# A change to a kernel

A Trainium2 kernel in raw Bass. Each change is traced through the code before it is run; then its result is given, and at the end why.

## The inputs

From the reference program:

~~~python
kernel_name = 'mk_recurrent_d2_jaxref_r8_5f2796'
~~~

The reference program's inputs, by name, type and shape:

~~~text
L0_attn_x: float32 [8, 512, 128]
L0_attn_down_w: float32 [128, 64]
L0_attn_down_b: float32 [64]
L0_attn_up_w: float32 [64, 128]
L0_attn_up_b: float32 [128]
L0_attn_norm1_w: float32 [64]
L0_attn_norm2_w: float32 [128]
L0_attn_qkv1_w: float32 [32, 96]
L0_attn_qkv1_b: float32 [96]
L0_attn_proj1_w: float32 [32, 32]
L0_attn_proj1_b: float32 [32]
L0_attn_rpb1: float32 [19, 8]
L0_attn_qkv2_w: float32 [32, 96]
L0_attn_qkv2_b: float32 [96]
L0_attn_proj2_w: float32 [32, 32]
L0_attn_proj2_b: float32 [32]
L0_attn_rpb2: float32 [39, 8]
L0_attn_ffn_w1: float32 [128, 256]
L0_attn_ffn_b1: float32 [256]
L0_attn_ffn_w2: float32 [256, 128]
L0_attn_ffn_b2: float32 [128]
L0_ffn_gate_w: float32 [8, 128]
L0_ffn_gate_b: float32 [8]
L0_ffn_w1: float32 [8, 256, 128]
L0_ffn_b1: float32 [8, 256]
L0_ffn_w3: float32 [8, 256, 128]
L0_ffn_b3: float32 [8, 256]
L0_ffn_w2: float32 [8, 128, 128]
L0_ffn_b2: float32 [8, 128]
L0_ffn_sw1: float32 [256, 128]
L0_ffn_sb1: float32 [256]
L0_ffn_sw3: float32 [256, 128]
L0_ffn_sb3: float32 [256]
L0_ffn_sw2: float32 [128, 128]
L0_ffn_sb2: float32 [128]
L1_attn_wq: float32 [128, 128]
L1_attn_wk: float32 [128, 128]
L1_attn_wv: float32 [128, 128]
L1_attn_wo: float32 [128, 128]
L1_attn_pope_bias: float32 [16, 8]
L1_ffn_ln_weight: float32 [128]
L1_ffn_router_w: float32 [128, 8]
L1_ffn_w1: float32 [8, 128, 352]
L1_ffn_w3: float32 [8, 128, 352]
L1_ffn_w2: float32 [8, 352, 128]
~~~

## The kernel

This version passes the check below. Parts that the changes do not touch are left out, as marked.

~~~python
from contextlib import ExitStack
import numpy as np
import concourse.bass as bass
from concourse import mybir
F32 = mybir.dt.float32
F32R = mybir.dt.float32r
ALU = mybir.AluOpType
ACT = mybir.ActivationFunctionType
AX = mybir.AxisListType
B, T, D = 8, 512, 128
NT = T // 128
E = 8
WIN = (10, 20)
# ... lines 14 to 19 left out
CHUNK_AT = {2: (0, 3), 3: (3, 7), 4: (7, 10)}
S_AT = (0, NWIN[0] * WIN[0] ** 2)
S_W = S_AT[1] + NWIN[1] * WIN[1] ** 2
H1, HD1 = 16, 8
# ... lines 24 to 49 stand in the diff
        def sb(name, shape, dt=F32):
            return ctx.enter_context(nc.sbuf_tensor(name, shape, dt))
        sem = {n: ctx.enter_context(nc.semaphore(n)) for n in " ".join(COUNTED.values()).split()}
        numbers = sorted(s.num for s in sem.values())
        counted = range(numbers[0], numbers[-1] + 1)
        assert len(counted) == len(numbers)
# ... lines 56 to 65 left out
        stacked, max_stacked, arrived = sem["stacked"], sem["max_stacked"], sem["arrived"]
        stored = ctx.enter_context(nc.semaphore("stored"))
        IDENT = sb("IDENT", [128, 128])
        HEADSUM = sb("HEADSUM", [128, 128])
        REV = sb("REV", [128, E])
# ... lines 71 to 94 left out
        SB0D = sb("SB0D", [128, 128])
# ... lines 96 to 103 left out
        W1D = sb("W1D", [128, E, NCH, 128])
# ... lines 105 to 115 left out
        SC = sb("SC", [128, 4100])
# ... lines 117 to 119 left out
        H = sb("H", [128, NT, 128])
        HT = sb("HT", [128, T])
        G = sb("G", [128, 2, 512])
        S0 = sb("S0", [128, NT, 128])
        RT = sb("RT", [128, 8, NT, E])
        RS = sb("RS", [128, 6, NT])
        CW = sb("CW", [128, NT, E])
        UL = sb("UL", [128, 2, 2, 512])
        TH = sb("TH", [128, 2, 512])
        A4 = sb("A4", [128, 4, 512])
        ACC = sb("ACC", [128, NT, 128])
        XRH = sb("XRH", [128, T], F32R)
# ... lines 132 to 155 stand in the diff
            eng.wait_ge(released, i + 1)
        block = ctx.enter_context(nc.Block())
        @block.sync
        def _(sp):
            x_t = A["x"].rearrange("(b t p) d -> b p t d", b=B, t=NT)
            y_t = A["y"].rearrange("(b t p) d -> b p t d", b=B, t=NT)
            sp.sem_inc(stored, 16)
            sp.dma_start(XIN[:], x_t[0]).then_inc(x_loaded, 16)
            n = [0]
            def small(dst, src):
                sp.dma_start(dst, src).then_inc(small_loaded, 16)
                n[0] += 1
            small(IDENT[:], A["ident"])
# ... lines 169 to 177 left out
            for r in range(2):
                small(WQKV[32 * r:32 * r + 32, r, :], A[f"qkv{r + 1}_w"])
                small(PROJB[32 * r:32 * r + 32, :], A[f"proj{r + 1}_b"])
                for g in range(4):
                    rows = slice(32 * g, 32 * g + 32)
                    small(QKVB[rows, r, :], A[f"qkv{r + 1}_b"])
# ... lines 184 to 210 left out
            def one_pass(i, last):
# ... lines 212 to 214 left out
                for comp in range(4):
                    if comp == 0:
                        sp.wait_ge(sem["hi"], 1)
                        sp.wait_ge(sem["lo"], 1)
                    dst = (QS, KS)[comp // 2]
                    for r, low in enumerate(((0, 0, 1), (0, 1, 0))[comp // 2]):
                        src = EF if low else EH
                        for par in range(2):
                            row = 64 * par + 16 * r + 8 * (comp % 2)
                            sp.dma_start(dst[row:row + 8, :, :].bitcast(F32),
                                         src[64 * par:64 * par + 64, comp, :]).then_inc(stacked, 16)
                sp.wait_ge(sem["m2"], 2)
# ... lines 227 to 232 left out
                sp.dma_start(y_t[i], S0[:]).then_inc(stored, 16)
# ... lines 234 to 239 left out
            sp.wait_ge(stored, 16 * (B + 1))
        @block.tensor
        def _(pe):
            def signal(ins, name):
                ins.then_inc(sem[name], 1)
            def transposes(i, src, rows, bank):
                for t in range(NT):
                    ins = pe.transpose(PS[0:rows, bank, 128 * t:128 * t + 128], src[:, t, :], IDENT[:])
                signal(ins, "tp")
            def tok_matmul(bank, width, lhs, rhs, name):
# ... lines 250 to 252 left out
                signal(ins, name)
# ... lines 254 to 258 left out
            def layer0(i):
                pe.wait_ge(sem["xn"], 1)
                transposes(i, XN, 128, 4)
                pe.wait_ge(sem["evac"], 1)
                tok_matmul(5, 64, XNT, DOWN[:], "down")
                tok_matmul(7, E, XNT, GATEW[:], "logits")
                for k in range(E + 3):
                    if k <= E:
                        for pair, ready, used in ((0, "gpair", "gused"), (1, "lpair", "lused")):
# ... lines 268 to 271 left out
                                                start=True, stop=True)
                            signal(ins, ready)
                    if k >= 2:
# ... lines 275 to 281 stand in the diff
                        for t in range(NT):
                            out = PS[:, 6, 128 * t:128 * t + 128]
                            if shared:
                                pe.matmul(out, CWT[:, 128 * t:128 * t + 128], B0D[:], start=True, stop=False)
                            ins = pe.matmul(out, AA[:, e % 2, 128 * t:128 * t + 128], W0D[:, e, :],
                                            start=not shared, stop=True)
                        signal(ins, "y")
                    attention0(i, k)
                pe.wait_ge(sem["gelu"], 2)
# ... lines 291 to 294 left out
                signal(ins, "ffn2")
            def attention0(i, k):
# ... lines 297 to 299 left out
                if k == 1:
                    pe.wait_ge(sem["evac"], 2)
# ... lines 302 to 309 left out
                    pe.wait_ge(sem["cw"], 1)
# ... lines 311 to 313 left out
                if k in CHUNK_AT:
                    for c in range(*CHUNK_AT[k]):
# ... lines 316 to 320 left out
                        else:
                            pe.wait_ge(sem["qkv_sb"], 2)
# ... lines 323 to 335 left out
                if k == 8:
                    pe.wait_ge(sem["ppT"], 1)
                    tok_matmul(5, 128, PPT, UPW[:], "up")
                if k == 9:
                    pe.wait_ge(sem["h"], 1)
                    transposes(i, H, 128, 4)
                if k == 10:
                    pe.wait_ge(sem["evac"], 3)
                    for c in range(2):
                        signal(pe.matmul(PS[:, 5 - c, :], FW1[:, 128 * c:128 * c + 128], HT[:],
                                         start=True, stop=True), "ffn1")
            def scores_for_max(i, h, half):
                n = 2 * h + half
                if n >= 2:
                    pe.wait_ge(sem["mx"], n - 1)
                rows = slice(64 * (h % 2), 64 * (h % 2) + SROWS)
                for s in range(2):
                    t = 2 * half + s
                    ins = pe.matmul(PS[:, 2 * half + s, :], QS[rows, h // 2, 128 * t:128 * t + 128],
                                    KS[rows, h // 2, :], start=True, stop=True)
                signal(ins, "mpair")
            def ff_pair(i, c):
                e, (f, m) = c // NCH, FCH[c % NCH]
                if c:
                    pe.wait_ge(sem["fused"], c)
                for s in range(2):
                    for n, (w, x) in enumerate(((W1H, XRH), (W1H, XRL), (W1L, XRH))):
                        ins = pe.matmul(PS[0:m, 4 + s, :], w[:, e, s, f:f + m], x[:], start=n == 0, stop=n == 2)
                signal(ins, "fpair")
# ... lines 365 to 371 stand in the diff
                                        A4[0:m, (NCH * e + c) % 4, 128 * t:128 * t + 128], W1D[0:m, e, c, :],
                                        start=c == 0 and t == 0, stop=c == NCH - 1 and t == NT - 1,
                                        skip_group_check=True)
                signal(ins, "y1")
            def layer1(i):
# ... lines 377 to 379 left out
                transposes(i, H, 128, 1)
                pe.wait_ge(sem["evac"], 4)
                for n in range(2):
                    signal(pe.matmul(PS[:, 2 + n, :], WATT[:, n, :], XNT[:], start=True, stop=True), "qk")
                tok_matmul(4, 128, XNT, WATT[:, 2, :], "v")
                pe.wait_ge(sem["evac"], 5)
# ... lines 386 to 435 stand in the diff
            with pe.Fori(0, B) as i:
                layer0(i)
                layer1(i)
                end_pass(pe, i)
        @block.scalar
        def _(act):
            def go(name, *a, **k):
                act.activation(*a, **k).then_inc(sem[name], 1)
            for n in range(2):
                act.wait_ge(stage_loaded, 32 * (n + 1))
                act.activation(W1H[:, 4 * n:4 * n + 4], STAGE, ACT.Copy).then_inc(setup_act, 1)
# ... lines 447 to 451 left out
            def layer0(i):
                act.wait_ge(sem["tp"], 1)
                go("evac", XNT[:], PS[:, 4, :], ACT.Copy)
                for k in range(E + 3):
                    if k <= E:
                        for s, (ready, used, done) in enumerate((("gpair", "gused", "h3g"), ("lpair", "lused", "h3l"))):
                            act.wait_ge(sem[ready], k + 1)
                            if k:
                                act.wait_ge(sem[used], k)
                            go(done, H3[:, s, :], PS[:, 2 * s + 1, :], ACT.Identity, bias=B0[:, k, 2 * s + 1:2 * s + 2])
# ... lines 462 to 469 stand in the diff
                    act.activation(XIT[:, 0:T], PS[0:64, 4, :], ACT.Copy, scale=N1W[:, 0:1])
                    go("evac", XIT[:, PADT:PADT + SHIFT[1]], PS[0:64, 4, 0:SHIFT[1]], ACT.Copy, scale=N1W[:, 0:1])
                    act.wait_ge(sem["lsub"], 1)
                    go("lexp", RT[:, 1], RT[:, 0], ACT.Exp)
                if k == 1:
                    for r in range(2):
                        act.wait_ge(sem["qkv"], r + 1)
                        for c in range(3):
                            ins = act.activation(QKV[r][:, c, :], PS[:, 5 - r, c * GRP[r]:(c + 1) * GRP[r]],
# ... lines 479 to 485 stand in the diff
                    s = SC[:, S_AT[r]:S_AT[r] + GRP[r] * WIN[r]]
                    go("wexp", s, s, ACT.Exp)
                if k == 7:
                    act.wait_ge(sem["proj"], 1)
                    go("ppT", PPT, PS[0:64, 4, :], ACT.Identity, bias=PROJB[:, 0:1])
# ... lines 491 to 493 left out
                if k == 9:
                    act.wait_ge(sem["tp"], 3)
                    go("evac", HT[:], PS[:, 4, :], ACT.Copy, scale=N2W[:, 0:1])
                if k == 10:
                    for c in range(2):
                        act.wait_ge(sem["ffn1"], c + 1)
                        go("gelu", G[:, c, :], PS[:, 5 - c, :], ACT.Gelu, bias=FB1[:, c:c + 1])
            def square_sums():
                for t in range(NT):
                    ins = act.activation(H[:, t, :], X1[:, t, :], ACT.Square, accum_out=SQ[:, t:t + 1])
                ins.then_inc(sem["sqs"], 1)
            def layer1(i):
                act.wait_ge(sem["acc"], E + 1)
                go("silu", TH[:, 0, :], ACC[:].rearrange("p t f -> p (t f)"), ACT.Tanh, scale=0.5)
                act.wait_ge(sem["xn"], 2)
                square_sums()
                act.wait_ge(sem["tp"], 4)
                go("evac", XNT[:], PS[:, 0, :], ACT.Copy)
                act.wait_ge(sem["tp"], 5)
                go("evac", HT[:], PS[:, 1, :], ACT.Copy, scale=LNW[:, 0:1])
                for n in range(2):
                    act.wait_ge(sem["qk"], n + 1)
                    go("qabs", AA[:, n, :], PS[:, 2 + n, :], ACT.Abs)
                for n in range(2):
                    act.wait_ge(sem["qabs"], n + 1)
                    go("qexp", AA[:, n, :], AA[:, n, :], ACT.Exp, scale=-1.0)
                for n in range(2):
# ... lines 521 to 541 stand in the diff
                act.wait_ge(sem["acc1"], E)
                go("silu", TH[:, 0, :], ACC[:].rearrange("p t f -> p (t f)"), ACT.Tanh, scale=0.5)
            with act.Fori(0, B) as i:
# ... lines 545 to 548 left out
        def _(pool):
            n = [0]
            def init(ins):
                n[0] += 1
                ins.then_inc(setup_pool, 1)
                pool.wait_ge(setup_pool, n[0])
            pool.memset(WQKV[:], 0.0).then_inc(zeroed, 1)
            pool.wait_ge(zeroed, 1)
            pool.memset(PROJ[:], 0.0).then_inc(zeroed, 1)
            pool.wait_ge(zeroed, 2)
            init(pool.memset(NHALF[:], -0.5))
# ... lines 560 to 566 stand in the diff
                w, s = WIN[r], SHIFT[r]
                init(pool.memset(MASK[r][96:128, 0:w - s, w - s:w], -100.0))
                init(pool.memset(MASK[r][96:128, w - s:w, 0:w - s], -100.0))
            pool.wait_ge(small_loaded, 16 * SMALL)
            for r in range(2):
                w = WIN[r]
                for q in range(w):
                    init(pool.tensor_copy(BIAS[r][:, q, :], RPB[r][:, w - 1 - q:2 * w - 1 - q]))
            assert n[0] == SETUP_P, n[0]
            pool.wait_ge(setup, SETUP_V)
            done = {}
            def go(name, ins):
                done[name] = done.get(name, 0) + 1
                ins.then_inc(sem[name], 1)
                pool.wait_ge(sem[name], done[name])
            def rsqrt(i, k, src, scale, eps):
                go("pstep", pool.tensor_scalar(VAR[:], src, scale, eps, ALU.mult, ALU.add))
                go("rstd", pool.tensor_tensor(RSTD[:], VAR[:], NHALF[:], ALU.pow))
            def layer0(i):
                pool.wait_ge(sem["stats"], 1)
                rsqrt(i, 1, MV[:, :, 1], 1.0, 1e-5)
                pool.wait_ge(sem["xn"], 1)
                go("xb", pool.tensor_tensor(X1[:], XN[:], bc(UPB[:], [128, NT, 128], 1), ALU.add))
                pool.wait_ge(sem["xi_sq"], 1)
# ... lines 591 to 602 stand in the diff
                        if k == k_sub:
                            pool.wait_ge(sem["wmax"], r + 1)
                            go("wsub", pool.tensor_tensor(s, s, bc(WM[r][:], [128, GRP[r], w], 2), ALU.subtract))
                        if k == k_pv:
# ... lines 607 to 609 left out
                            go("wpv", pool.tensor_tensor(s, s, bc(v, [128, NWIN[r], w, w], 2), ALU.mult))
                    if k == 8:
                        pool.wait_ge(sem["sqs"], 1)
                        rsqrt(i, 3, SQ[:], 1.0 / 128, 1e-6)
                    if k == 9:
                        pool.wait_ge(sem["h"], 1)
                        go("xb", pool.tensor_tensor(X1[:], X1[:], bc(FB2[:], [128, NT, 128], 1), ALU.add))
            def layer1(i):
                pool.wait_ge(sem["stats"], 2)
                rsqrt(i, 4, MV[:, :, 1], 1.0, 1e-5)
                pool.wait_ge(sem["sqs"], 2)
                rsqrt(i, 5, SQ[:], 1.0 / 128, 1e-5)
# ... lines 622 to 627 stand in the diff
                pool.wait_ge(sem["out"], 1)
                pool.wait_ge(arrived, 4)
                pool.sem_clear(counted)
                pool.sem_inc(released, 1)
        @block.vector
        def _(dve):
            count = [0]
            def go(name, ins):
                ins.then_inc(sem[name], 1)
            def step(i, ins):
                count[0] += 1
                ins.then_inc(sem["step"], 1)
                dve.wait_ge(sem["step"], count[0])
            n = [0]
            def init(ins):
                n[0] += 1
                ins.then_inc(setup, 1)
                dve.wait_ge(setup, n[0])
            for half in range(2):
                dve.wait_ge(setup_act, half + 1)
                hi = W1H[:, 4 * half:4 * half + 4]
                init(dve.tensor_tensor(W1L[:, 4 * half:4 * half + 4], STAGE, hi.bitcast(F32), ALU.subtract))
                if half == 0:
                    init(dve.memset(PB[:, 5:6], 0.0))
            dve.wait_ge(small_loaded, 16 * SMALL)
            pi = float(np.pi)
            init(dve.tensor_scalar(PB[:, 0:1], POPEB[:], 0.0, -2.0 * pi, ALU.min, ALU.max))
            init(dve.tensor_scalar(PB[:, 1:2], PB[:, 0:1], pi, 0.5, ALU.add, ALU.mult))
            init(dve.scalar_tensor_tensor(PB[:, 2:3], PB[:, 1:2], -1.0, PB[:, 1:2], ALU.mult, ALU.min))
            init(dve.tensor_scalar(PB[:, 2:3], PB[:, 2:3], pi / 2, None, ALU.add))
            assert n[0] == SETUP_H
            dve.wait_ge(setup_act, SETUP_A)
            init(dve.scalar_tensor_tensor(PB[:, 0:1], PB[:, 3:4], 2.0, PB[:, 4:5], ALU.mult, ALU.mult))
            init(dve.scalar_tensor_tensor(PB[:, 1:2], PB[:, 3:4], 2.0, PB[:, 3:4], ALU.mult, ALU.mult))
            init(dve.tensor_scalar(PB[:, 1:2], PB[:, 1:2], 1.0, None, ALU.subtract))
            init(dve.tensor_scalar(PB[:, 2:3], PB[:, 0:1], -1.0, None, ALU.mult))
            for m, (first, second) in enumerate(((0, 0), (1, 2))):
                init(dve.tensor_scalar(TRIG[:, 2 + m, :], TRIG[:, m, :], PB[:, 1:2], None, ALU.mult))
                init(dve.scalar_tensor_tensor(TRIG[:, 2 + m, :], TRIG[:, 1 - m, :], PB[:, second:second + 1],
                                              TRIG[:, 2 + m, :], ALU.mult, ALU.add))
            init(dve.tensor_scalar(QKVB[:, :, 0:1], QKVB[:, :, 0:1], 0.5, None, ALU.mult))
            assert n[0] == SETUP_V, n[0]
            dve.wait_ge(setup_pool, SETUP_P)
            dve.wait_ge(moe_loaded, 16 * 5)
            def layernorm(i, k, src, dst):
                for t in range(NT):
                    ins = dve.bn_stats(STAT[:, t, :], src[:, t, :])
                step(i, ins)
# ... lines 676 to 678 left out
                dve.wait_ge(sem["stats"], k)
                dve.wait_ge(sem["rstd"], 3 * k - 2)
                for t in range(NT):
# ... lines 682 to 693 stand in the diff
                step(i, dve.tensor_tensor(RT[:, 1], RT[:, 1], bc(RS[:, 2], s4, 2), ALU.mult))
                key = 1
                if biased:
                    key = 2
                    step(i, dve.tensor_tensor(RT[:, 2], RT[:, 1], bc(GATEB[:], s4, 1), ALU.add))
                for pick in range(2):
                    hot = RT[:, 3 + pick]
                    step(i, dve.tensor_reduce(RS[:, 3], RT[:, key], AX.X, ALU.max))
                    step(i, dve.tensor_tensor(hot, RT[:, key], bc(RS[:, 3], s4, 2), ALU.is_equal))
                    step(i, dve.tensor_tensor(hot, hot, bc(REV[:], s4, 1), ALU.mult))
                    step(i, dve.tensor_reduce(RS[:, 3], hot, AX.X, ALU.max))
                    step(i, dve.tensor_tensor(hot, hot, bc(RS[:, 3], s4, 2), ALU.is_equal))
                    if pick == 0:
# ... lines 707 to 713 stand in the diff
                layernorm(i, 1, XIN, XN)
                for k in range(E + 3):
                    if k <= E:
                        for s, (pair, h3, used) in enumerate((("gpair", "h3g", "gused"), ("lpair", "h3l", "lused"))):
                            dve.wait_ge(sem[pair], k + 1)
                            dve.wait_ge(sem[h3], k + 1)
                            if k >= 2:
# ... lines 721 to 749 stand in the diff
                step(i, dve.scalar_tensor_tensor(ACC[:], ACC[:], 0.5, S0[:], ALU.mult, ALU.mult))
                go("layer0", dve.tensor_tensor(XA[:], ACC[:], XIN[:], ALU.add))
                dve.wait_ge(sem["layer0"], 1)
            def attention0(i, k):
                if k == 0:
                    dve.wait_ge(sem["down"], 1)
                    step(i, dve.tensor_tensor(XI[:], ntok(PS[:, 5, 0:256]), bc(DOWNB[:], [128, NT, 64], 1), ALU.add))
                    step(i, dve.tensor_tensor(H[:, :, 0:64], XI[:], XI[:], ALU.mult))
# ... lines 758 to 764 stand in the diff
                        dve.wait_ge(sem["qkv_sb"], 2)
                    for c in range(first, last + 2):
                        if c < last:
# ... lines 768 to 770 left out
                            if c >= 2:
                                dve.wait_ge(sem["S"], c - 1)
                            dst = G[:, c % 2, 0:m * WIN[r] ** 2].rearrange("p (w q k) -> p w q k", w=m, q=WIN[r])
                            go("prod", dve.tensor_tensor(dst, bc(q, full, 3), bc(kk, full, 2), ALU.mult))
                        if c - 2 >= first:
                            r, w, m = CHUNKS[c - 2]
                            a = WIN[r] ** 2
                            dve.wait_ge(sem["S"], c - 1)
                            dst = SC[:, S_AT[r] + w * a:S_AT[r] + (w + m) * a].rearrange("p (w a) -> p w a", w=m)
                            src = PS[:, 4 + c % 2, 0:m * a].rearrange("p (w a) -> p w a", w=m)
                            bias = BIAS[r][:].rearrange("p q k -> p (q k)")
                            go("S_sb", dve.tensor_tensor(dst, src, bc(bias, [128, m, a], 1), ALU.add))
                            dve.wait_ge(sem["S_sb"], c - 1)
                if k in (2, 4):
                    r = k // 2 - 1
                    w, lastw = WIN[r], (PADT // WIN[r] - 1) % NWIN[r]
                    s = SC[96:128, S_AT[r] + lastw * w * w:S_AT[r] + (lastw + 1) * w * w]
                    step(i, dve.tensor_tensor(s, s, MASK[r][96:128].rearrange("p q k -> p (q k)"), ALU.add))
                    s = SC[:, S_AT[r]:S_AT[r] + GRP[r] * w].rearrange("p (n k) -> p n k", k=w)
                    go("wmax", dve.tensor_reduce(WM[r][:], s, AX.X, ALU.max))
                if k in (4, 6):
                    r = k // 2 - 2
                    s = SC[:, S_AT[r]:S_AT[r] + GRP[r] * WIN[r]].rearrange("p (n k) -> p n k", k=WIN[r])
                    dve.wait_ge(sem["wexp"], r + 1)
                    go("wsum", dve.tensor_reduce(WM[r][:], s, AX.X, ALU.add))
                    dve.wait_ge(sem["wsum"], r + 1)
                    step(i, dve.reciprocal(WM[r][:], WM[r][:]))
                if k in (5, 7):
                    r = k // 2 - 2
                    s = SC[:, S_AT[r]:S_AT[r] + GRP[r] * WIN[r]].rearrange("p (n k) -> p n k", k=WIN[r])
                    dve.wait_ge(sem["wpv"], r + 1)
                    step(i, dve.tensor_reduce(WO[r][:], s, AX.X, ALU.add))
                    go("wout", dve.tensor_tensor(WO[r][:], WO[r][:], WM[r][:], ALU.mult))
                if k == 8:
                    dve.wait_ge(sem["up"], 1)
                    dve.wait_ge(sem["xb"], 1)
                    go("x1", dve.tensor_tensor(X1[:], ntok(PS[:, 5, :]), X1[:], ALU.add))
                    dve.wait_ge(sem["x1"], 1)
                    dve.wait_ge(sem["rstd"], 3)
                    go("h", dve.tensor_tensor(H[:], X1[:], bc(RSTD[:], [128, NT, 128], 2), ALU.mult))
            def chunk(i, c):
                m = FCH[c % NCH][1]
# ... lines 813 to 833 stand in the diff
            def layer1(i):
                layernorm(i, 2, XA, X1)
# ... lines 836 to 841 stand in the diff
                for n in range(2):
                    dve.wait_ge(sem["mag"], n + 1)
                    go("emb_cos", dve.tensor_tensor(EF[:, 2 * n, :], TH[:, n, :], TRIG[:, 2 * n, :], ALU.mult))
                dve.wait_ge(sem["emb_cos"], 2)
                dve.wait_ge(sem["emb_sin"], 2)
# ... lines 847 to 882 stand in the diff
                step(i, dve.scalar_tensor_tensor(ACC[:], ACC[:], 0.5, ntok(PS[:, 1, :]), ALU.mult, ALU.mult))
                go("out", dve.tensor_tensor(S0[:], ACC[:], XA[:], ALU.add))
            with dve.Fori(0, B) as i:
# ... lines 886 to 892 stand in the diff
    g = {n: np.asarray(v) for n, v in inputs.items()}
    dense = np.ascontiguousarray
    w1 = np.concatenate([g["L0_ffn_w1"], g["L0_ffn_sw1"][None]])
# ... lines 896 to 901 left out
    order = np.array([(2 * j + par) * HD1 + d for par in range(2) for d in range(HD1) for j in range(8)])
    watt = np.stack([g["L1_attn_wq"].T[:, order], g["L1_attn_wk"].T[:, order],
                     g["L1_attn_wv"].T, g["L1_attn_wo"].T], 1)
    inv = np.float32(10000.0) ** (-(np.arange(HD1, dtype=np.float32) / np.float32(HD1)))
    freq = np.arange(T, dtype=np.float32)[None, :] * inv.astype(np.float32)[:, None]
    freq = freq[order % HD1].astype(np.float64)
    trig = np.stack([np.cos(freq), np.sin(freq)], 1).astype(np.float32)
    arrays = {
# ... lines 910 to 912 left out
        "rev": np.tile(np.arange(E, 0, -1, dtype=np.float32), (128, 1)),
# ... lines 914 to 927 left out
    ins, aps = {}, {}
# ... lines 929 to 935 left out
~~~

## The check

Each version is built for the chip and then run in the instruction-level simulator with its race detector on. The run must end, and the outputs must be finite and agree with the reference within bounds. A version can fail by a data race, a semaphore race, a deadlock, NaN or inf, wrong values, a read of memory that it has not written, or a refusal by the build. The simulator fills memory that was never written with NaN and refuses most reads of bytes that still belong to an earlier tile. The race detector takes semaphore waits and drains, with what follows from them, as order. Queue order serves between TensorE's matmuls and transposes, except in the row-tile case below; on another engine it does not order a compute instruction's write after an earlier compute instruction's read, whatever the distance. It also counts as data races, when nothing orders them, two engines on one PSUM bank and 32-partition quadrant, reads included; two matmuls from different row tiles of one tiling mode into one bank and quadrant; and two Pool instructions in which different Q7 cores both read or both write the same 16 partitions, the cores being counted from each operand's start partition. A wait on an engine's compute instruction covers its earlier compute instructions. Most reads of SBUF or PSUM bytes last written under another tensor's name are refused, padding included.

## Change 1, to the kernel above

~~~diff
--- before.py
+++ after.py
@@ -24,26 +24,39 @@
 FF = 352
 FCH = [(0, 128), (128, 128), (256, 96)]
 NCH = len(FCH)
-STEPS = 83
+V_W = H1 * (HD1 + 1) + 32 - (HD1 + 1)
 SMALL = 51
 SETUP_H, SETUP_V, SETUP_P, SETUP_A = 7, 16, 41, 4
+LEAD = 6
 SROWS = 48
 LIMIT, ALPHA = 7.0, 1.702
 COUNTED = {
     "TensorE":
-        "tp down logits gpair lpair y qkv cwt S proj up ffn1 ffn2 qk v fpair mpair y1 mt st pv wo",
+        "tp down logits gpair lpair y qkv cwt S proj up ffn1 ffn2 qk v fpair mpair y1 oq mt st pv wo",
     "ScalarE":
-        "evac lexp h3g h3l th qkv_sb cwT wexp ppT sqs gelu qabs qexp qln v_sb fth ex silu",
+        "evac lexp h3g h3l th ys ys1 qkv_sb cwT wexp ppT sqs gelu qabs qexp qln v_sb fth ex silu",
     "GpSimd":
         "rstd gg lc wsub wpv xb emb_sin pstep",
     "VectorE":
         "stats xn xi_sq xi lsub cw gused lused a acc prod S_sb wmax wsum wout x1 h s0 layer0 xrh mag "
-        "emb_cos hi lo mx m2 fused acc1 ot out step",
+        "emb_cos hi lo mx m2 fused acc1 oe ot out step",
     "DMA":
         "stacked max_stacked",
     "all":
         "arrived",
 }
+def plan1():
+    pairs, out, c = 2 * H1, [], 0
+    for n in range(pairs + 1):
+        upto = LEAD + (E * NCH - LEAD) * n // pairs
+        while c < upto:
+            out.append(("chunk", c))
+            if c % NCH == 0 and c:
+                out.append(("down", c // NCH - 1))
+            c += 1
+        if n < pairs:
+            out.append(("max", n))
+    return out
 def build(nc, A):
     ctx = ExitStack()
     with ctx:
@@ -132,24 +145,23 @@
         XRL = sb("XRL", [128, T], F32R)
         QS = sb("QS", [128, 8, T], F32R)
         KS = sb("KS", [128, 8, T], F32R)
-        V = sb("V", [128, NT, H1, HD1 + 1])
+        V = sb("V", [128, NT, V_W])
         MX = sb("MX", [128, NT, H1])
-        DEN = sb("DEN", [128, 2, 32])
+        DEN = sb("DEN", [128, 4, 16])
         PS = ctx.enter_context(nc.psum_tensor("PS", [128, 8, 512], F32))
         AA, H3 = A4[:, 0:2, :], A4[:, 2:4, :]
         PPT = HT[0:64, :]
         CWT = XN[0:E].rearrange("p t f -> p (t f)")
         XA = XN
+        YS = S0
         EH = SC[:, 0:4 * T].rearrange("p (c n) -> p c n", c=4)
         M2 = G[0:H1]
         EF = UL[:].rearrange("p a b n -> p (a b) n")
-        P = SC[:, 0:4096].rearrange("p (s k n) -> p s k n", s=2, k=NT)
+        P = SC[:, 0:4096].rearrange("p (s a n) -> p s a n", s=2, a=4)
         STAGE = SC[:, 0:4 * 2 * FF].rearrange("p (e b f) -> p e b f", e=4, b=2)
         ntok = lambda ap: ap.rearrange("p (t f) -> p t f", t=NT)
         def bc(ap, shape, axis):
             return ap.unsqueeze(axis).to_broadcast(shape)
-        def obank(h):
-            return PS[:, 7 if h < 8 else 6, 0:288].rearrange("p (h t d) -> p h t d", h=8, t=NT)
         def end_pass(eng, i):
             eng.wait_ge(sem["out"], 1)
             eng.sem_inc(arrived, 1)
@@ -275,7 +287,7 @@
                         e = k - 2
                         pe.wait_ge(sem["a"], e + 1)
                         if e:
-                            pe.wait_ge(sem["acc"], e)
+                            pe.wait_ge(sem["ys"], e)
                         shared = e == E
                         if shared:
                             pe.wait_ge(sem["cwT"], 1)
@@ -365,7 +377,7 @@
             def ff_down(i, e):
                 pe.wait_ge(sem["fused"], NCH * (e + 1))
                 if e:
-                    pe.wait_ge(sem["acc1"], e)
+                    pe.wait_ge(sem["ys1"], e)
                 for c, (f, m) in enumerate(FCH):
                     for t in range(NT):
                         ins = pe.matmul(PS[:, 6, 128 * t:128 * t + 128],
@@ -386,50 +398,57 @@
                 tok_matmul(7, E, HT, ROUTW[:], "logits")
                 pe.wait_ge(sem["v_sb"], 1)
                 pe.wait_ge(sem["xrh"], 2)
-                ff_pair(i, 0)
-                pe.wait_ge(stacked, 16 * 24)
-                for hp in range(8):
-                    scores_for_max(i, 2 * hp, 0)
-                    if hp:
-                        ff_pair(i, 3 * hp)
-                    scores_for_max(i, 2 * hp, 1)
-                    ff_pair(i, 3 * hp + 1)
-                    if hp:
-                        ff_down(i, hp - 1)
-                    scores_for_max(i, 2 * hp + 1, 0)
-                    ff_pair(i, 3 * hp + 2)
-                    scores_for_max(i, 2 * hp + 1, 1)
+                for what, n in plan1():
+                    if what == "chunk":
+                        ff_pair(i, n)
+                    elif what == "down":
+                        ff_down(i, n)
+                    else:
+                        if n == 0:
+                            pe.wait_ge(stacked, 16 * 24)
+                        scores_for_max(i, n // 2, n % 2)
                 pe.wait_ge(sem["mx"], 32)
                 for t in range(NT):
                     ins = pe.transpose(PS[0:H1, 7, 128 * t:128 * t + 128], MX[:, t, :], IDENT[:])
                 signal(ins, "mt")
                 ff_down(i, E - 1)
                 pe.wait_ge(max_stacked, 16 * 4)
-                for h in range(H1 + 1):
-                    if h < H1:
-                        rows = slice(64 * (h % 2), 64 * (h % 2) + SROWS + 2)
+                for n in range(4 * NT + 2):
+                    if n < 4 * NT:
+                        k = n % NT
                         for half in range(2):
-                            if h:
-                                pe.wait_ge(sem["ex"], 2 * h - 1 + half)
-                            for s in range(2):
-                                k = 2 * half + s
-                                ins = pe.matmul(PS[:, 2 * half + s, :], KS[rows, h // 2, 128 * k:128 * k + 128],
+                            if n:
+                                pe.wait_ge(sem["ex"], 2 * n - 1 + half)
+                            for a in range(2 * half, 2 * half + 2):
+                                h = n // NT * 4 + a
+                                rows = slice(64 * (h % 2), 64 * (h % 2) + SROWS + 2)
+                                ins = pe.matmul(PS[:, a, :], KS[rows, h // 2, 128 * k:128 * k + 128],
                                                 QS[rows, h // 2, :], start=True, stop=True)
                             signal(ins, "st")
-                    if h:
-                        g = h - 1
-                        pe.wait_ge(sem["ex"], 2 * g + 2)
-                        if g == 0:
+                    if 1 <= n <= 4 * NT:
+                        g, k = divmod(n - 1, NT)
+                        pe.wait_ge(sem["ex"], 2 * n)
+                        if n == 1:
                             pe.wait_ge(sem["m2"], 2)
-                        if g == 8:
-                            pe.wait_ge(sem["acc1"], E)
-                        out = obank(g)
-                        for q in range(NT):
-                            for k in range(NT):
-                                ins = pe.matmul(out[:, g % 8, q, :], P[:, g % 2, k, 128 * q:128 * q + 128],
-                                                V[:, k, g, :], start=k == 0, stop=k == NT - 1)
+                        if n == 5:
+                            pe.wait_ge(sem["ys1"], E)
+                        if g >= 2 and k == 0:
+                            pe.wait_ge(sem["oe"], g - 1)
+                        for a in range(4):
+                            at = (4 * g + a) * (HD1 + 1)
+                            ins = pe.matmul(PS[32 * a:32 * a + 32, 7 - g % 2, :], V[:, k, at:at + 32],
+                                            P[:, (n - 1) % 2, a, :], start=k == 0, stop=k == NT - 1)
                         signal(ins, "pv")
-                pe.wait_ge(sem["ot"], 2)
+                    if n >= 2 and (n - 2) % NT == NT - 1:
+                        g = (n - 2) // NT
+                        pe.wait_ge(sem["oe"], g + 1)
+                        if g >= 2:
+                            pe.wait_ge(sem["ot"], g - 1)
+                        for t in range(NT):
+                            ins = pe.transpose(PS[:, 4 + g % 2, 128 * t:128 * t + 128],
+                                               A4[:, g % 2, 128 * t:128 * t + 128], IDENT[:])
+                        signal(ins, "oq")
+                pe.wait_ge(sem["ot"], 4)
                 transposes(i, H, 128, 0)
                 pe.wait_ge(sem["evac"], 6)
                 tok_matmul(1, 128, HT, WATT[:, 3, :], "wo")
@@ -462,8 +481,21 @@
                         act.wait_ge(sem["gg"], k + 1)
                         if k >= 2:
                             act.wait_ge(sem["a"], k - 1)
-                        go("th", TH[:, k % 2, :], UL[:, k % 2, 0, :], ACT.Tanh, scale=0.5 * ALPHA)
+                        go("th", TH[:, k % 2, :], UL[:, k % 2, 0, :], ACT.Silu, scale=ALPHA)
+                    if k >= 2:
+                        e = k - 2
+                        act.wait_ge(sem["y"], e + 1)
+                        if e == 0:
+                            act.wait_ge(stored, 16 * (i + 1))
+                        if e:
+                            act.wait_ge(sem["acc"], e)
+                        weighted(e, "ys", CW[:, :, e:e + 1] if e < E else None)
                     attention0(i, k)
+            def weighted(e, name, gate):
+                for t in range(NT):
+                    ins = act.activation(YS[:, t, :], PS[:, 6, 128 * t:128 * t + 128], ACT.Copy,
+                                         scale=1.0 / ALPHA if gate is None else gate[:, t, :])
+                ins.then_inc(sem[name], 1)
             def attention0(i, k):
                 if k == 0:
                     act.wait_ge(sem["tp"], 2)
@@ -479,7 +511,7 @@
                                                  ACT.Identity, bias=QKVB[:, r, c:c + 1], scale=0.5 if c == 0 else 1.0)
                         ins.then_inc(sem["qkv_sb"], 1)
                     act.wait_ge(sem["cwt"], 1)
-                    go("cwT", CWT, PS[0:E, 7, :], ACT.Copy, scale=4.0)
+                    go("cwT", CWT, PS[0:E, 7, :], ACT.Copy, scale=ALPHA ** 2)
                 if k in (3, 5):
                     r = k // 2 - 1
                     act.wait_ge(sem["wsub"], r + 1)
@@ -521,21 +553,27 @@
                     act.wait_ge(sem["qexp"], n + 1)
                     go("qln", AA[:, n, :], AA[:, n, :], ACT.Ln, bias=1.0)
                 act.wait_ge(sem["v"], 1)
-                go("v_sb", V[:, :, :, 0:HD1], PS[:, 4, :].rearrange("p (t h d) -> p t h d", t=NT, h=H1), ACT.Copy)
+                go("v_sb", V[:, :, 0:H1 * (HD1 + 1)].rearrange("p t (h d) -> p t h d", h=H1)[:, :, :, 0:HD1], PS[:, 4, :].rearrange("p (t h d) -> p t h d", t=NT, h=H1), ACT.Copy)
                 act.wait_ge(sem["lsub"], 2)
                 go("lexp", RT[:, 1], RT[:, 0], ACT.Exp)
-                for c in range(E * NCH):
-                    f, m = FCH[c % NCH]
-                    act.wait_ge(sem["fpair"], c + 1)
-                    if c >= 2:
-                        act.wait_ge(sem["fused"], c - 1)
-                    go("fth", TH[0:m, c % 2, :], PS[0:m, 4, :], ACT.Tanh, scale=0.5)
-                for h in range(H1):
+                for what, n in plan1() + [("down", E - 1)]:
+                    if what == "chunk":
+                        m = FCH[n % NCH][1]
+                        act.wait_ge(sem["fpair"], n + 1)
+                        if n >= 2:
+                            act.wait_ge(sem["fused"], n - 1)
+                        go("fth", TH[0:m, n % 2, :], PS[0:m, 4, :], ACT.Silu)
+                    elif what == "down":
+                        act.wait_ge(sem["y1"], n + 1)
+                        if n:
+                            act.wait_ge(sem["acc1"], n)
+                        weighted(n, "ys1", CW[:, :, n:n + 1])
+                for n in range(4 * NT):
                     for half in range(2):
-                        act.wait_ge(sem["st"], 2 * h + half + 1)
-                        if h >= 2:
-                            act.wait_ge(sem["pv"], h - 1)
-                        go("ex", P[:, h % 2, 2 * half:2 * half + 2, :], PS[:, 2 * half:2 * half + 2, :], ACT.Exp,
+                        act.wait_ge(sem["st"], 2 * n + half + 1)
+                        if n >= 2:
+                            act.wait_ge(sem["pv"], n - 1)
+                        go("ex", P[:, n % 2, 2 * half:2 * half + 2, :], PS[:, 2 * half:2 * half + 2, :], ACT.Exp,
                            scale=HD1 ** -0.5)
                 act.wait_ge(sem["tp"], 6)
                 go("evac", HT[:], PS[:, 0, :], ACT.Copy)
@@ -560,7 +598,7 @@
             for r in range(2):
                 init(pool.memset(MASK[r][96:128], 0.0))
             init(pool.memset(XIT[:, T:XIT_W], 0.0))
-            init(pool.memset(V[:, :, :, HD1:HD1 + 1], 1.0))
+            init(pool.memset(V[:], 1.0))
             for row in (32, 96):
                 init(pool.memset(KS[row:row + SROWS - 32 + 2].bitcast(F32), 1.0))
             for r in range(2):
@@ -591,12 +629,16 @@
                 rsqrt(i, 2, SQ[:], 1.0 / 64, 1e-6)
                 for k in range(E + 3):
                     if k <= E:
-                        u = UL[:, k % 2, 0, :]
                         v = UL[:, k % 2, 1, :]
-                        pool.wait_ge(sem["gused"], k + 1)
-                        go("gg", pool.tensor_scalar(u, u, LIMIT, None, ALU.min))
                         pool.wait_ge(sem["lused"], k + 1)
                         go("lc", pool.tensor_scalar(v, v, LIMIT, -LIMIT, ALU.min, ALU.max))
+                    if k >= 2:
+                        e = k - 2
+                        pool.wait_ge(sem["ys"], e + 1)
+                        if e:
+                            go("acc", pool.tensor_tensor(ACC[:], YS[:], ACC[:], ALU.add))
+                        else:
+                            go("acc", pool.tensor_tensor(ACC[:], YS[:], bc(SB0D[:], [128, NT, 128], 1), ALU.add))
                     for r, (k_sub, k_pv) in enumerate(((2, 4), (4, 6))):
                         w = WIN[r]
                         s = SC[:, S_AT[r]:S_AT[r] + GRP[r] * w].rearrange("p (n k) -> p n k", k=w)
@@ -622,6 +664,12 @@
                 for n in range(2):
                     pool.wait_ge(sem["mag"], n + 1)
                     go("emb_sin", pool.tensor_tensor(EF[:, 2 * n + 1, :], TH[:, n, :], TRIG[:, 2 * n + 1, :], ALU.mult))
+                for e in range(E):
+                    pool.wait_ge(sem["ys1"], e + 1)
+                    if e:
+                        go("acc1", pool.tensor_tensor(ACC[:], YS[:], ACC[:], ALU.add))
+                    else:
+                        go("acc1", pool.tensor_copy(ACC[:], YS[:]))
             with pool.Fori(0, B) as i:
                 layer0(i)
                 layer1(i)
@@ -682,12 +730,13 @@
                     ins = dve.tensor_scalar(dst[:, t, :], src[:, t, :], MV[:, t, 0:1], RSTD[:, t:t + 1],
                                             ALU.subtract, ALU.mult)
                 go("xn", ins)
-            def routing(i, k, biased):
-                s4 = [128, NT, E]
+            def routing_logits(i, k):
                 logits = ntok(PS[:, 7, 0:NT * E])
                 dve.wait_ge(sem["logits"], k)
                 step(i, dve.tensor_reduce(RS[:, 0], logits, AX.X, ALU.max))
-                go("lsub", dve.tensor_tensor(RT[:, 0], logits, bc(RS[:, 0], s4, 2), ALU.subtract))
+                go("lsub", dve.tensor_tensor(RT[:, 0], logits, bc(RS[:, 0], [128, NT, E], 2), ALU.subtract))
+            def routing(i, k, biased, scale):
+                s4 = [128, NT, E]
                 dve.wait_ge(sem["lexp"], k)
                 step(i, dve.tensor_reduce(RS[:, 1], RT[:, 1], AX.X, ALU.add))
                 step(i, dve.reciprocal(RS[:, 2], RS[:, 1]))
@@ -707,7 +756,7 @@
                         step(i, dve.scalar_tensor_tensor(RT[:, 5], hot, -1e30, RT[:, key], ALU.mult, ALU.add))
                         key = 5
                 step(i, dve.tensor_tensor(RT[:, 6], RT[:, 3], RT[:, 4], ALU.add))
-                go("cw", dve.scalar_tensor_tensor(CW[:], RT[:, 6], 0.5, RT[:, 1], ALU.mult, ALU.mult))
+                go("cw", dve.scalar_tensor_tensor(CW[:], RT[:, 6], scale, RT[:, 1], ALU.mult, ALU.mult))
                 dve.wait_ge(sem["cw"], k)
             def layer0(i):
                 dve.wait_ge(x_loaded, 16 * (i + 1))
@@ -721,29 +770,21 @@
                                 dve.wait_ge(sem["a"], k - 1)
                             go(used, dve.scalar_tensor_tensor(UL[:, k % 2, s, :], PS[:, 2 * s, :],
                                                               B0[:, k, 2 * s:2 * s + 1], H3[:, s, :], ALU.add, ALU.mult))
+                        dve.wait_ge(sem["gused"], k + 1)
+                        u = UL[:, k % 2, 0, :]
+                        go("gg", dve.tensor_scalar(u, u, LIMIT, None, ALU.min))
                     if 1 <= k <= E + 1:
                         e = k - 1
                         th = TH[:, e % 2, :]
                         dve.wait_ge(sem["th"], e + 1)
-                        step(i, dve.scalar_tensor_tensor(th, th, 1.0, UL[:, e % 2, 0, :], ALU.add, ALU.mult))
                         dve.wait_ge(sem["lc"], e + 1)
                         if e >= 2:
                             dve.wait_ge(sem["y"], e - 1)
                         go("a", dve.scalar_tensor_tensor(AA[:, e % 2, :], UL[:, e % 2, 1, :], 1.0, th, ALU.add, ALU.mult))
-                    if k >= 2:
-                        e = k - 2
-                        dve.wait_ge(sem["y"], e + 1)
-                        if e:
-                            dve.wait_ge(sem["acc"], e)
-                        for t in range(NT):
-                            gate = CW[:, t, e:e + 1] if e < E else 0.5
-                            ins = dve.scalar_tensor_tensor(ACC[:, t, :], PS[:, 6, 128 * t:128 * t + 128], gate,
-                                                           ACC[:, t, :] if e else SB0D[:], ALU.mult, ALU.add)
-                        go("acc", ins)
                     attention0(i, k)
                 dve.wait_ge(sem["ffn2"], 1)
                 dve.wait_ge(sem["xb"], 2)
-                dve.wait_ge(stored, 16 * (i + 1))
+                dve.wait_ge(sem["acc"], E + 1)
                 step(i, dve.tensor_tensor(S0[:], ntok(PS[:, 4, :]), X1[:], ALU.add))
                 dve.wait_ge(sem["silu"], 1)
                 step(i, dve.scalar_tensor_tensor(ACC[:], ntok(TH[:, 0, :]), 1.0, ACC[:], ALU.add, ALU.mult))
@@ -758,7 +799,8 @@
                     go("xi_sq", dve.tensor_reduce(SQ[:], H[:, :, 0:64], AX.X, ALU.add))
                     dve.wait_ge(sem["rstd"], 2)
                     go("xi", dve.tensor_tensor(XI[:], XI[:], bc(RSTD[:], [128, NT, 64], 2), ALU.mult))
-                    routing(i, 1, True)
+                    routing_logits(i, 1)
+                    routing(i, 1, True, 1.0 / ALPHA)
                 if k in CHUNK_AT:
                     first, last = CHUNK_AT[k]
                     if k == 2:
@@ -813,21 +855,9 @@
                 th = TH[0:m, c % 2, :]
                 dve.wait_ge(sem["fpair"], c + 1)
                 dve.wait_ge(sem["fth"], c + 1)
-                step(i, dve.scalar_tensor_tensor(th, th, 1.0, PS[0:m, 4, :], ALU.add, ALU.mult))
                 if c >= 4:
                     dve.wait_ge(sem["y1"], (c - 4) // NCH + 1)
                 go("fused", dve.tensor_tensor(A4[0:m, c % 4, :], PS[0:m, 5, :], th, ALU.mult))
-            def accumulate(i, e):
-                dve.wait_ge(sem["y1"], e + 1)
-                if e:
-                    dve.wait_ge(sem["acc1"], e)
-                for t in range(NT):
-                    y, gate = PS[:, 6, 128 * t:128 * t + 128], CW[:, t, e:e + 1]
-                    if e:
-                        ins = dve.scalar_tensor_tensor(ACC[:, t, :], y, gate, ACC[:, t, :], ALU.mult, ALU.add)
-                    else:
-                        ins = dve.tensor_scalar(ACC[:, t, :], y, gate, None, ALU.mult)
-                go("acc1", ins)
             def row_max(i, h, half):
                 dve.wait_ge(sem["mpair"], 2 * h + half + 1)
                 go("mx", dve.tensor_reduce(MX[:, 2 * half:2 * half + 2, 8 * (h % 2) + h // 2], PS[:, 2 * half:2 * half + 2, :], AX.X, ALU.max))
@@ -836,6 +866,11 @@
                 dve.wait_ge(sem["xn"], 2)
                 dve.wait_ge(sem["rstd"], 5)
                 go("h", dve.tensor_tensor(H[:], X1[:], bc(RSTD[:], [128, NT, 128], 2), ALU.mult))
+                dve.wait_ge(sem["evac"], 5)
+                go("xrh", dve.tensor_copy(XRH[:], HT[:]))
+                dve.wait_ge(sem["xrh"], 1)
+                go("xrh", dve.tensor_tensor(XRL[:], HT[:], XRH[:].bitcast(F32), ALU.subtract))
+                routing_logits(i, 2)
                 for n in range(2):
                     dve.wait_ge(sem["qln"], n + 1)
                     go("mag", dve.scalar_tensor_tensor(TH[:, n, :], PS[:, 2 + n, :], 0.0, AA[:, n, :], ALU.max, ALU.add))
@@ -847,36 +882,30 @@
                 go("hi", dve.tensor_copy(EH.bitcast(F32R), EF))
                 dve.wait_ge(sem["hi"], 1)
                 go("lo", dve.tensor_tensor(EF, EF, EH, ALU.subtract))
-                dve.wait_ge(sem["evac"], 5)
-                go("xrh", dve.tensor_copy(XRH[:], HT[:]))
-                dve.wait_ge(sem["xrh"], 1)
-                go("xrh", dve.tensor_tensor(XRL[:], HT[:], XRH[:].bitcast(F32), ALU.subtract))
-                routing(i, 2, False)
-                chunk(i, 0)
-                for hp in range(8):
-                    row_max(i, 2 * hp, 0)
-                    if hp:
-                        chunk(i, 3 * hp)
-                    row_max(i, 2 * hp, 1)
-                    chunk(i, 3 * hp + 1)
-                    if hp:
-                        accumulate(i, hp - 1)
-                    row_max(i, 2 * hp + 1, 0)
-                    chunk(i, 3 * hp + 2)
-                    row_max(i, 2 * hp + 1, 1)
+                routing(i, 2, False, 1.0)
+                for what, n in plan1():
+                    if what == "chunk":
+                        chunk(i, n)
+                    elif what == "max":
+                        row_max(i, n // 2, n % 2)
                 dve.wait_ge(sem["mt"], 1)
                 go("m2", dve.tensor_scalar(M2[:, 0, :].bitcast(F32R), PS[0:H1, 7, :], -1.0, None, ALU.mult))
                 dve.wait_ge(sem["m2"], 1)
                 go("m2", dve.scalar_tensor_tensor(M2[:, 1, :].bitcast(F32R), PS[0:H1, 7, :], -1.0, M2[:, 0, :],
                                                   ALU.mult, ALU.subtract))
-                accumulate(i, E - 1)
-                for g in range(2):
-                    dve.wait_ge(sem["pv"], 8 * g + 8)
-                    o = obank(8 * g)
-                    den = DEN[:, g, :].rearrange("p (h t) -> p h t", h=8)
+                for g in range(4):
+                    dve.wait_ge(sem["pv"], NT * (g + 1))
+                    if g == 0:
+                        dve.wait_ge(sem["y1"], E)
+                    if g >= 2:
+                        dve.wait_ge(sem["oq"], g - 1)
+                    go("oe", dve.tensor_copy(A4[:, g % 2, :], PS[:, 7 - g % 2, :]))
+                    dve.wait_ge(sem["oq"], g + 1)
+                    o = PS[:, 4 + g % 2, :].rearrange("p (t a r) -> p t a r", t=NT, a=4)
+                    den = DEN[:, g, :].rearrange("p (t a) -> p t a", t=NT)
                     step(i, dve.reciprocal(den, o[:, :, :, HD1]))
-                    dst = H[:].rearrange("p t (h d) -> p h t d", h=H1)[:, 8 * g:8 * g + 8]
-                    go("ot", dve.tensor_tensor(dst, o[:, :, :, 0:HD1], bc(den, [128, 8, NT, HD1], 3), ALU.mult))
+                    dst = H[:].rearrange("p t (h d) -> p t h d", h=H1)[:, :, 4 * g:4 * g + 4]
+                    go("ot", dve.tensor_tensor(dst, o[:, :, :, 0:HD1], bc(den, [128, NT, 4, HD1], 3), ALU.mult))
                 dve.wait_ge(sem["silu"], 2)
                 step(i, dve.scalar_tensor_tensor(ACC[:], ntok(TH[:, 0, :]), 1.0, ACC[:], ALU.add, ALU.mult))
                 dve.wait_ge(sem["wo"], 1)
@@ -886,7 +915,6 @@
                 layer0(i)
                 layer1(i)
                 end_pass(dve, i)
-            assert count[0] == STEPS, count[0]
 def kernel(**inputs):
     import concourse.bacc as bacc
     from concourse.bass_utils import run_bass_kernel_spmd
~~~

### Trace

1. Hunks in order.
- Constants: `V_W` = 144+32-9 = 167, `LEAD` = 6; semaphores `ys`, `ys1`, `oe`, `oq`; `plan1()`.
- Tensors: `V` flat [128, NT, 167], `DEN` [128,4,16], `YS = S0`, `P` re-viewed per head; `obank` removed.
- PE: `y` waits `ys`, `y1` waits `ys1`; plan loop; attention output to banks 7/6 in column tiles, transposed into banks 4/5.
- ACT: Silu for Tanh, `weighted` copies bank 6 to `YS`, `cwT` scale, layer 1 plan loop.
- Pool: `V` memset, `gg` moves away, `acc`/`acc1` arrive.
- DVE: `gg` arrives, accumulation leaves, routing is split, `xrh` and the logits move ahead of `mag`, new output stage.

2. Arithmetic of layer 0. Before: (tanh(αu/2)+1)·u = 2uσ(αu), gate 0.5·cw. Now Silu gives αuσ(αu) and the gate is cw/α. The bias path is cw/α · α² · 1/α = cw, against 0.5·4·0.5 = 1 before. Layer 1: 2xσ·0.5 becomes xσ·1.0. The values agree.

3. `plan1`. n=0: upto 6, chunks 0..5 with down 0 after chunk 3, then max 0. n=16: upto 6+9 = 15. n=32: upto 24, down 6 after chunk 21. `ff_down(E-1)` stands apart on PE and is appended on ACT. DVE chunk 4 needs `y1` ≥ 1; PE issues down 0 after pair 3, with `fused` 3 met. Chunk 7 needs `y1` 2, issued after pair 6. No cycle.

4. Does `YS` overwrite the output being stored? ACT has `act.wait_ge(stored, 16 * (i + 1))` at e=0. For e ≥ 1 it waits for `acc` e, which Pool raises once `YS` is read. DVE then writes `S0` after `sem["acc"], E + 1`. Bank 6 is released to PE by `ys` e. Closed.

5. Can layer 0 lock up? At k=4, Pool needs `ys` 3, which needs ACT at k=4, which needs `y` 3 from PE at k=4, which needs `a` 3 from DVE at k=3. ACT's `acc` 2 comes from Pool at k=3, past `wsub`, which DVE feeds at k=2. Pool's acc at k=10 needs `y` 9, hence `a` 9 from DVE at k=9. Each wait looks back or to an earlier part of the same trip. UL slots: DVE at k≥2 waits for `a` k-1, and that `a` followed `th` and `lc`, so the ACT read is covered.

6. Attention output. h=15: at=135, 135+32 = 167, inside `V_W`, and the tail holds 1.0 from Pool's memset. The outputs sit at partitions 32a, one column tile each with K=128 rows, so each `start` clears one quadrant of the bank, as the Trainium skill's PSUM page states for zero regions. After the transpose, column 128t+32a+r matches `"p (t a r)"`, and r=8 is the denominator. `H` and `den` shapes are [128,4,4,8] and [128,4,4].

7. Slots there. st half 0 of trip n waits for `ex` 2n-1, the exp of (n-1, 0). ACT writing P[n%2] waits for `pv` n-1, the reader of trip n-2. Bank 7-g%2 is reused after `oe` g-1; A4[g%2] after `oq` g-1; bank 4+g%2 after `ot` g-1. Bank 6 at n=5 waits for `ys1` E. Row tiles: bank a always takes heads of parity a%2, and reuse waits for `ex`. All closed.

8. Moved lines in DVE layer 1. Order now: `h`, wait `evac` 5, `xrh` twice, `routing_logits(i, 2)` (raises `lsub` 2), then `mag` n=0,1 into `TH[:, n, :]`, then `emb_cos` reading `TH`, then waits for `emb_cos` 2 and `emb_sin` 2, `hi`, `lo`, routing, chunks. Pool's `emb_sin` also reads `TH[:, n, :]` after `mag`. Previously both `xrh` increments and `lsub` 2 stood after the DVE waits for `emb_cos` 2 and `emb_sin` 2. What relied on that order?

9. PE: after the logits matmul it waits for `v_sb` 1 and `xrh` 2, then `plan1` yields chunk 0 first. `ff_pair(i, 0)` has `if c:` false, so it waits on nothing more, and raises `fpair` 1. The wait for `stacked` 24 comes only at max 0, after six chunks.

10. ACT: qabs, qexp, qln, then `v` 1, `v_sb`, `lsub` 2, `lexp`, then chunk 0: wait `fpair` 1 and, because n<2, no `fused` wait. It issues `go("fth", TH[0:m, n % 2, :], PS[0:m, 4, :], ACT.Silu)`, writing `TH[0:128, 0, :]`.

11. Is that write ordered after the `mag` write and the embedding reads of `TH[:, 0, :]`? The ACT chain holds: `fpair` 1 ← PE ← `v_sb`, `xrh` 2; and `lsub` 2 ← DVE. Both DVE signals come before `mag` in DVE's program. No wait on ACT or PE before `fth` 0 names `mag`, `emb_cos`, `emb_sin`, `hi`, `lo` or `stacked`. In the other direction, `mag` waits only for `qln`, and Pool's `emb_sin` for `mag`. So ACT's write of `TH` slot 0 is unordered with DVE's write, DVE's read and Pool's read. The printed hunks are contiguous here. In the old order `xrh` 2 carried the cover.

12. Slot 1: `fth` 1 needs `fpair` 2, hence `fused` 1, hence DVE past the embedding waits. Only slot 0 is exposed. Banks 2/3 read by `mag` are untouched by pair 0 (banks 4, 5), and scores wait for `stacked`.

13. Forecast: the rest of the rewrite is consistent in values, slots and waits. The early `xrh` and `lsub` free `fth` 0 to write `TH[:, 0, :]` while `mag`, `emb_cos` and `emb_sin` still use it. This missing order exists on every schedule in the first pass, so the race detector should report a data race. Damaged embeddings would be a consequence met later.

Verdict before the run: it fails with a data race (chance of passing: 4 in 100).

### Result

The version failed with a data race.

~~~text
RaceCondition: Single-core race (core 0)
WRITE(TH) without proper synchronization with prior op READ(TH) which is Pool instruction #83, but this WRITE is only synchronized with Pool instructions through #82.
Prior Instruction I-1685 :  PL TensorTensor wait:S[mag]>=1 out=[dt.float32@UL_set+512:[[2048, 128], [1, 512]]] in=[dt.float32@TH_set:[[1024, 128], [1, 512]], dt.float32@TRIG_set+512:[[2048, 128], [1, 512]]] op=AluOpType.mult  update:S[emb_sin]++1
Current Instruction I-1275 : ACT Activation wait:S[fpair]>=1 out=[dt.float32@TH_set:[[1024, 128], [1, 512]]] in=[dt.float32@PS_set+2048:[[4096, 128], [1, 512]], 0, 1, 0] func=ActivationFunctionType.Silu  update:S[fth]++1
~~~

## Trying a fix

Step 11 found this fault. ACT's I-1275, the first `fth` into `TH` slot 0, knows Pool only through #82, while #83, I-1685, is the `emb_sin` read of that slot. The repair must order `fth` 0 after both readers, `emb_sin` and `emb_cos`; keeping the early `xrh`, ACT is one place for it.

~~~diff
--- before.py
+++ after.py
@@ -557,4 +557,6 @@
                 act.wait_ge(sem["lsub"], 2)
                 go("lexp", RT[:, 1], RT[:, 0], ACT.Exp)
+                act.wait_ge(sem["emb_cos"], 1)
+                act.wait_ge(sem["emb_sin"], 1)
                 for what, n in plan1() + [("down", E - 1)]:
                     if what == "chunk":
~~~

Count 1 on each semaphore covers both slot 0 readers, and through them the `mag` write. Slot 1 stays covered by `fused` 1. Both products need only `mag`, fed by `qln`, which ACT issues earlier, so no cycle appears, and ACT waits before `out` lets the pass end and the counts clear. The remaining risk is a second fault hidden behind this one, in the column-tiled attention output or its transposes. Chance of passing: 84 in 100.

The patched version passed the check.

The run confirms that the first `fth` is now ordered after both products that read `TH` slot 0, and that no second fault was hidden; the patched version was not run on a chip. The patch cures the fault. It holds `fth` 0, and what ACT issues after it, until the first cosine and sine products are done; DVE issues its first cosine after both `mag` writes, so those come before `fth` 0 as well. The early `xrh` and `lsub` stay, and count 1 leaves the second pair of products outside the added waits.

## Why change 1 failed

The deciding rule is in the Trainium skill's overview page: the engines synchronize only through semaphores, and unsynchronized concurrent access to the same memory is a real hazard.

Before the change, DVE executed `dve.wait_ge(sem["emb_cos"], 2)` and `dve.wait_ge(sem["emb_sin"], 2)` before it raised `xrh` and `lsub` 2, so those signals carried the order to PE and ACT. On a chip the same missing order can damage the embeddings; this was not run.

The trace in hindsight. Steps 8 to 11 decided it, and they hold: the moved signals, PE's early first chunk, ACT's missing wait and the shared `TH` slot 0. The message confirms the Pool read in step 11. It does not name the DVE pairs there, the `mag` write and the `emb_cos` read, but they follow from the code and are covered by the added `emb_cos` wait. Step 12 holds as well: the patched version adds no wait for slot 1 and passes. Recounted: `V_W` 167, down 0 after chunk 3, upto 15 at n=16, down 6 after chunk 21, `y1` 2 for chunk 7. The patched version settles, for the simulator only, the closings of steps 3 to 7.

To carry over. When a signal is moved earlier past waits on its own engine, list every buffer whose reuse elsewhere relied on that signal to carry those waits, especially the first trip, which often has no slot wait of its own.
